# A change to a kernel

A Trainium2 kernel in raw Bass. Each change is traced through the code before it is run; then its result is given, and at the end why.

## The inputs

The reference program's inputs, by name, type and shape:

~~~text
x: float32 [3125, 128]
src: int32 [103125]
dst: int32 [103125]
edge_type_200: int32 [103125]
edge_weight: float32 [103125]
L0_gnn_W_self: float32 [128, 128]
L0_gnn_b_self: float32 [128]
L0_gnn_W_nb: float32 [128, 128]
L0_gnn_b_nb: float32 [128]
L0_gnn_gamma: float32 [128]
L0_gnn_beta: float32 [128]
L1_gnn_mlp_w1: float32 [256, 64]
L1_gnn_mlp_b1: float32 [64]
L1_gnn_mlp_w2: float32 [64, 1]
L1_gnn_mlp_b2: float32 [1]
L1_gnn_conv_w: float32 [128, 128]
L1_gnn_conv_b: float32 [128]
L2_gnn_rel_emb: float32 [200, 128]
L2_gnn_W_lin: float32 [128, 128]
L2_gnn_W_attn: float32 [1, 128]
~~~

## The kernel

This version passes the check below. Parts that the changes do not touch are left out, as marked.

~~~python
from contextlib import ExitStack
import concourse.bass as bass
from concourse import mybir
F32 = mybir.dt.float32
BF16 = mybir.dt.bfloat16
I32 = mybir.dt.int32
ALU = mybir.AluOpType
ACT = mybir.ActivationFunctionType
AX = mybir.AxisListType
P = 128
N = 3125
F = 128
HID = 64
NREL = 200
E = 103125
B = (N + P - 1) // P
SLOT = 64
NG = -(-B // 4)
PB = (B + 1) // 2
BE = 2 * PB
# ... lines 21 to 25 left out
GT = 16
GC = -(-(E + SLOT) // (P * GT))
EP = GC * P * GT
ST = EP // P
# ... lines 30 to 36 left out
def build(nc, x, src, dst, etype, eweight, w_self, b_self, w_nb, b_nb, gamma, beta,
          w1, b1, w2, b2, conv_w, conv_b, rel, w_lin_t, w_attn, out):
    ctx = ExitStack()
    with ctx:
        def sb(name, shape, dt=F32):
            return ctx.enter_context(nc.sbuf_tensor(name, shape, dt))
        def sem(name):
            return ctx.enter_context(nc.semaphore(name))
# ... lines 45 to 48 left out
        STR = sb("STR", [P, 2, 2, B, P])
        stream = STR[:].rearrange("p a q h d -> p (a q h d)")
        T1 = stream[:, 0:B * F].rearrange("p (b f) -> p b f", f=F)
        T2 = stream[:, B * F:2 * B * F].rearrange("p (b f) -> p b f", f=F)
        STC = stream[:, 0:B2 * P].bitcast(BF16).rearrange("p (a x d) -> p a x d", a=2, x=B2)
        TB3 = stream[:, B2 * P:B2 * P + 3 * B * F // 2].bitcast(BF16).rearrange("p (b w f) -> p b w f", w=3, f=F)
        inT = stream[:, 2 * B * F:2 * B * F + 4 * 4 * P].rearrange("p (a n) -> p a n", a=4)
        GB = [stream[:, i * SLOT * HID:(i + 1) * SLOT * HID] for i in range(2)]
        SB = [t.bitcast(BF16).rearrange("p (x d) -> p x d", d=P) for t in
              (stream[:, 2 * SLOT * HID:2 * SLOT * HID + B2 * P // 2], TB[:].rearrange("p b f -> p (b f)"))]
        aggf = AGG[:].rearrange("p b f -> p (b f)")
        QB = aggf[:, 0:B * HID].rearrange("p (b f) -> p b f", f=HID)
        BC = [stream[:, i * 1024:(i + 1) * 1024].bitcast(BF16) for i in range(4)]
        srcE = sb("srcE", [P, BE, SLOT], I32)
        typE = sb("typE", [P, BE, SLOT], I32)
        ewE = sb("ewE", [P, BE, SLOT])
        maskE = sb("maskE", [P, BE, SLOT])
# ... lines 66 to 78 left out
        free = 2 * SLOT * HID + B2 * P // 2
        PG = [t.rearrange("p (t f) -> p t f", f=HID) for t in
              (LO[2][:].rearrange("p a b -> p (a b)").bitcast(F32), LO[3][:].rearrange("p a b -> p (a b)").bitcast(F32),
               stream[:, free:free + GT * HID], aggf[:, B * HID:B * HID + GT * HID])]
# ... lines 83 to 87 left out
        slotI = sb("slotI", [P, SLOT])
# ... lines 89 to 93 left out
        w1_s = sb("w1_s", [F, 2 * HID])
# ... lines 95 to 97 left out
        bias1 = sb("bias1", [P, 2 * HID])
        biasc = sb("biasc", [P, F])
        gam_s = sb("gam_s", [P, F])
        bet_s = sb("bet_s", [P, F])
        wat_s = sb("wat_s", [P, F])
        w2_s = sb("w2_s", [P, HID])
        b2_s = sb("b2_s", [P, 1])
        rel_s = sb("rel_s", [P, 2, F])
        dstS = T2[:, 0:7, :].rearrange("p b f -> p (b f)")[:, 0:HTP].bitcast(I32)
        dnext = AGG[:, 0:7, :].rearrange("p b f -> p (b f)")[:, 0:HT].bitcast(I32)
        ddiff = AGG[:, 7:14, :].rearrange("p b f -> p (b f)")[:, 0:HT]
        dloI = T2[:, 7:14, :].rearrange("p b f -> p (b f)")[:, 0:HTP].bitcast(I32)
        dlo = T1[:, 0:4, :].rearrange("p b f -> p (b f)").bitcast(BF16)[:, 0:HTP]
        dhi = T1[:, 4:8, :].rearrange("p b f -> p (b f)").bitcast(BF16)[:, 0:HTP]
        tmpE = T1[:, 0:13, :].rearrange("p b f -> p (b f)").rearrange("p (b s) -> p b s", s=SLOT)
        tmpI = T2[:, 0:13, :].rearrange("p b f -> p (b f)").bitcast(I32).rearrange("p (b s) -> p b s", s=SLOT)
        bfE = T1[:, 13:20, :].rearrange("p b f -> p (b f)").bitcast(BF16)[:, 0:BE * SLOT].rearrange(
            "p (b s) -> p b s", s=SLOT)
        bfT = T2[:, 13:20, :].rearrange("p b f -> p (b f)").bitcast(BF16)[:, 0:BE * SLOT].rearrange(
            "p (b s) -> p b s", s=SLOT)
        deg = sb("deg", [P, BE])
        tot = sb("tot", [P, B])
        scn = sb("scn", [P, B])
        rowf = sb("rowf", [P, B])
        rowI = sb("rowI", [P, B], I32)
        c1 = sb("c1", [P, BE])
        c2 = sb("c2", [P, BE])
        c3 = sb("c3", [P, BE])
        c4 = sb("c4", [P, BE])
        flagI = sb("flagI", [1, 1], I32)
        bad = sb("bad", [P, 4])
        dinv = sb("dinv", [P, B])
        dis = sb("dis", [P, B])
        stab = sb("stab", [P, 3, B], BF16)
        rtab = sb("rtab", [P, 3, 2], BF16)
        rcol = sb("rcol", [P, 2])
# ... lines 134 to 139 stand in the diff
        gsrc, gdst, gtyp = (t[:].bitcast(I32)[:, 0:ST] for t in (loT, hiT, thT))
        gdstF, gwF, gew = (t.bitcast(F32)[:, 0:ST] for t in (wT[0], wT[2], mT[:]))
        gadj = wT[1].bitcast(I32)[:, 0:ST]
        LOf = [LO[i][:].rearrange("p a b -> p (a b)").bitcast(F32) for i in range(4)]
        gA, gB, gM, gMx = (LOf[0][:, i * P:(i + 1) * P] for i in range(4))
        gG, gO = LOf[1][:, 0:AW], LOf[1][:, AW:2 * AW]
        gPQ = LOf[1][:, 2 * AW:2 * AW + 2 * HID]
        gLow = LOf[2][:, 0:P]
        gc = LOf[2][:, P:P + 16]
        gi = LOf[2][:, P + 16:P + 20].bitcast(I32)
        zeros = stream[:, 0:AR * AW // P]
        p_tab = nc.dram_tensor("p_tab", (B * P, HID), F32).ap()
        p_flat = nc.dram_tensor("p_flat", (EP, HID), F32).ap()
        lo_dram = nc.dram_tensor("lo_dram", (PB, P, P), BF16).ap()
        tl_dram = nc.dram_tensor("tl_dram", (PB, P, P), BF16).ap()
        q_tab = nc.dram_tensor("q_tab", (B * P, HID), F32).ap()
        tab = nc.dram_tensor("tab", (B * P, F), F32).ap()
        acc = nc.dram_tensor("acc", (AR, AW), F32).ap()
        seg = nc.dram_tensor("seg", (AR, 1), F32).ap()
        s_tab = nc.dram_tensor("s_tab", (B * P, 1), F32).ap()
        r_tab = nc.dram_tensor("r_tab", (2 * P, 1), F32).ap()
        strips = nc.dram_tensor("strips", (PB, P, B2 * P), BF16).ap()
        x_loaded = sem("x_loaded")
        dst_loaded = sem("dst_loaded")
        w_loaded = sem("w_loaded")
        idx_loaded = sem("idx_loaded")
# ... lines 166 to 171 stand in the diff
        deg_ready = sem("deg_ready")
        prefix_done = sem("prefix_done")
        row_ready = sem("row_ready")
        src_rows = sem("src_rows")
        ew_rows = sem("ew_rows")
        typ_rows = sem("typ_rows")
        tin_ready = sem("tin_ready")
        tout_ready = sem("tout_ready")
        tout_used = sem("tout_used")
        lo_ready = sem("lo_ready")
        lo_stored = sem("lo_stored")
        col_ready = sem("col_ready")
        col_done = sem("col_done")
        lin_in = sem("lin_in")
        tp_ready = sem("tp_ready")
        inT_ready = sem("inT_ready")
        lin_ready = sem("lin_ready")
        lin_taken = sem("lin_taken")
        pass_in = sem("pass_in")
        hot_full = sem("hot_full")
        chunk_built = sem("chunk_built")
        chunk_saved = sem("chunk_saved")
        spmm_done = sem("spmm_done")
        agg_saved = sem("agg_saved")
        strip_put = [sem(f"strip_put{i}") for i in range(2)]
        strip_got = [sem(f"strip_got{i}") for i in range(2)]
        p_ready = sem("p_ready")
        p_stored = sem("p_stored")
        q_saved = sem("q_saved")
        idx_set = sem("idx_set")
        p_got = [sem(f"p_got{i}") for i in range(4)]
        p_put = [sem(f"p_put{i}") for i in range(4)]
        blk_got = [sem(f"blk_got{i}") for i in range(2)]
        blk_added = sem("blk_added")
        blk_gelu = sem("blk_gelu")
        blk_used = sem("blk_used")
# ... lines 208 to 216 left out
        g_low = sem("g_low")
        g_seg_in = sem("g_seg_in")
        g_seg_set = sem("g_seg_set")
        g_pass_in = sem("g_pass_in")
        g_tab_set = sem("g_tab_set")
        g_sums = sem("g_sums")
        g_col = sem("g_col")
        g_col_set = sem("g_col_set")
        names = ["first"] + [f"wt{i}" for i in range(3)] + [f"pass{i}" for i in range(6)]
        tile_sems = {k: {x: sem(f"{k}_{x}") for x in
                         ("staged", "got", "row", "scaled", "summed", "ready", "added")} for k in names}
        final_ready = sem("final_ready")
        out_stored = sem("out_stored")
        block = ctx.enter_context(nc.Block())
        x_v = x.rearrange("(b p) f -> p b f", p=P)
        out_v = out.rearrange("(b p) f -> p b f", p=P)
        CHUNKS_BEFORE = [0, 2 * NCH, 3 * NCH, None, None]
        def choose(eng, rows, general):
            eng.wait_ge(flag_ready, 1)
            flag = eng.value_load(flagI[0:1, 0:1])
            with eng.If(flag == 1):
                rows()
            with eng.Else():
                general()
        @block.sync
        def _(sp):
            sp.dma_start(dstS[0:HP, 0:HT], dst[0:E, :].rearrange("(p t) o -> p (t o)", p=HP)).then_inc(dst_loaded, 16)
            sp.dma_start(dnext[0:HP, :], dst[1:E + 1, :].rearrange("(p t) o -> p (t o)", p=HP)).then_inc(dst_loaded, 16)
            sp.dma_start(X[:], x_v).then_inc(x_loaded, 16)
            for t, a in ((wself_s[:], w_self), (wnb_s[:], w_nb), (w1_s[:, 0:HID], w1[0:F, :]),
                         (w1_s[:, HID:2 * HID], w1[F:2 * F, :]), (conv_s[:], conv_w), (wlin_s[:], w_lin_t),
                         (bias0[:, 0, :], b_self.broadcast_to([P, F])), (bias0[:, 1, :], b_nb.broadcast_to([P, F])),
                         (bias1[:, HID:2 * HID], b1.broadcast_to([P, HID])), (biasc[:], conv_b.broadcast_to([P, F])),
                         (gam_s[:], gamma.broadcast_to([P, F])), (bet_s[:], beta.broadcast_to([P, F])),
                         (wat_s[:], w_attn.broadcast_to([P, F])), (w2_s[:], w2.broadcast_to([P, HID])),
# ... lines 252 to 257 stand in the diff
                sp.dma_start(lo_dram.rearrange("k d e -> d k e"), bfE.rearrange("p (k q) s -> p k (q s)", q=2)).then_inc(lo_stored, 16)
                sp.wait_ge(lo_ready, 2)
                sp.dma_start(tl_dram.rearrange("k d e -> d k e"), bfT.rearrange("p (k q) s -> p k (q s)", q=2)).then_inc(lo_stored, 16)
                sp.wait_ge(p_ready, 1)
                sp.dma_start(p_tab.rearrange("(b p) f -> p b f", p=P), T1[:, :, 0:HID]).then_inc(p_stored, 16)
                flat = p_flat.rearrange("(c p t) f -> c p (t f)", p=P, t=GT)
                def put(c, u, k):
# ... lines 265 to 270 stand in the diff
                for c in range(GC // 4 * 4, GC):
                    put(c, c % 4, 16 * GT * (c // 4 + 1))
                sp.wait_ge(s_ready, 1)
                lod = lo_dram.rearrange("k (c d) e -> (k c) (d e)", d=CW)
                tld = tl_dram.rearrange("k (c d) e -> (k c) (d e)", d=CW)
                def broadcast(c, u):
                    sp.dma_start(BC[2 * u], lod[bass.ds(c, 1), :].broadcast_to([P, CW * P])).then_inc(bc_got[2 * u], 16)
                    sp.dma_start(BC[2 * u + 1], tld[bass.ds(c, 1), :].broadcast_to([P, CW * P])).then_inc(bc_got[2 * u + 1], 16)
                for u in range(2):
                    broadcast(u, u)
                with sp.Fori(1, NCH // 2) as i:
                    for u in range(2):
                        sp.wait_ge(bc_hot, i * 2 + (u - 1))
                        broadcast(i * 2 + u, u)
                def fetch(g, k, par, first):
                    if not first:
                        sp.wait_ge(spmm_done, k + (g * PB - 1))
                    sp.dma_start(STC[:, par].rearrange("p x d -> p (x d)"),
                                 strips[bass.ds(k, 1)].rearrange("k p n -> p (k n)")).then_inc(strip_got[par], 16)
                sp.wait_ge(strip_put[0], 16 * (PB - PB // 2))
                sp.wait_ge(strip_put[1], 16 * (PB // 2))
                for g in (3, 4):
                    if g == 3:
                        sp.wait_ge(pass_in, g + 1)
                    else:
                        sp.wait_ge(spmm_done, g * PB)
                    fetch(g, 0, 0, True)
                    fetch(g, 1, 1, True)
                    with sp.Fori(1, PB // 2) as m:
                        fetch(g, m * 2, 0, False)
                        fetch(g, m * 2 + 1, 1, False)
                    fetch(g, PB - 1, 0, False)
            def general():
                for t, a in ((gsrc, src), (gdst, dst), (gtyp, etype), (gew, eweight)):
                    sp.dma_start(t, a.rearrange("(p t) o -> p (t o)", p=P)).then_inc(g_loaded, 16)
                sp.wait_ge(g_seg_in, 1)
# ... lines 307 to 317 left out
                sp.dma_start(p_tab.rearrange("(b p) f -> p b f", p=P), T1[:, :, 0:HID]).then_inc(p_stored, 16)
                sp.dma_start(q_tab.rearrange("(b p) f -> p b f", p=P), T1[:, :, HID:2 * HID]).then_inc(p_stored, 16)
# ... lines 320 to 322 left out
                with nc.allow_non_contiguous_dma(reason="columns of the look-ups"):
                    sp.dma_start(s_tab.rearrange("(b p) o -> p (b o)", p=P), c3[:, 0:B]).then_inc(g_col_set, 16)
# ... lines 325 to 327 left out
                sums(5)
            choose(sp, rows, general)
            sp.wait_ge(final_ready, 1)
            sp.dma_start(out_v, T1).then_inc(out_stored, 16)
            sp.wait_ge(out_stored, 16)
        @block.gpsimd
        def _(pool):
            made = [0]
            def made_one(ins):
                made[0] += 1
                ins.then_inc(const_made, 1)
            made_one(pool.iota(T1[:, 8:24, :].rearrange("p b f -> p (b f)").bitcast(I32), [[1, P], [0, CW]], base=0, channel_multiplier=0))
            made_one(pool.iota(slotI[:].bitcast(I32), [[1, SLOT]], base=0, channel_multiplier=0))
            made_one(pool.iota(iotaP[:].bitcast(I32), [[0, 1]], base=0, channel_multiplier=1))
            made_one(pool.memset(ones[:], 1.0))
            pool.wait_ge(const_made, 4)
            made_one(pool.affine_select(out=ident[:], in_=ones[:], compare_op=ALU.is_equal, fill=0.0,
                                        base=0, pattern=[[-1, P]], channel_multiplier=1))
            made_one(pool.affine_select(out=upper[:], in_=ones[:], compare_op=ALU.is_gt, fill=0.0,
                                        base=0, pattern=[[1, P]], channel_multiplier=-1))
            def rows():
                pool.wait_ge(row_ready, 1)
                for arr, dstt, s in ((src, srcE, src_rows), (eweight, ewE, ew_rows), (etype, typE, typ_rows)):
                    for b in range(B):
                        pool.indirect_dma_start(out=dstt[:, b, :], out_offset=None, in_=arr,
                                                in_offset=bass.IndirectOffsetOnAxis(ap=rowI[:, b:b + 1], axis=0)).then_inc(s, 16)
                pool.wait_ge(idx_loaded, 16)
                pool.wait_ge(p_stored, 16)
                def gather(c, u, k, put):
                    if put is not None:
                        pool.wait_ge(p_put[u], put)
                    pool.tensor_copy(idxS[u][:], idxA[:, bass.ds(c, 1), :].rearrange("p c t -> p (c t)")).then_inc(idx_set, 1)
                    pool.wait_ge(idx_set, k)
                    pool.nop(nofuse=True)
                    for t in range(GT):
                        pool.indirect_dma_start(out=PG[u][:, t, :], out_offset=None, in_=p_tab,
                                                in_offset=bass.IndirectOffsetOnAxis(ap=idxS[u][:, t:t + 1], axis=0)).then_inc(p_got[u], 16)
                def slots(b, par, k, used, puts):
                    pool.tensor_copy(idxB[par][:], rowI[:, bass.ds(b, 1)]).then_inc(idx_set, 1)
                    pool.wait_ge(idx_set, k)
                    for u, n in puts:
                        pool.wait_ge(p_put[u], n)
                    if used is not None:
                        pool.wait_ge(blk_used, used)
# ... lines 372 to 394 stand in the diff
                def gather(o, t, i, s):
                    pool.indirect_dma_start(out=o, out_offset=None, in_=t,
                                            in_offset=bass.IndirectOffsetOnAxis(ap=gi[:, i:i + 1], axis=0)).then_inc(s, 16)
                pool.affine_select(out=gLow, in_=ones[:], compare_op=ALU.is_gt, fill=0.0,
                                   base=0, pattern=[[-1, P]], channel_multiplier=1).then_inc(g_low, 1)
                s = tile_sems["first"]
                pool.wait_ge(g_seg_set, 16)
                with pool.Fori(0, ST) as t:
                    pool.wait_ge(s["staged"], t + 1)
                    gate()
                    gather(gc[:, 0:1], seg, 0, s["got"])
                    pool.wait_ge(s["ready"], t + 1)
                    gate()
                    pool.indirect_dma_start(out=seg, out_offset=bass.IndirectOffsetOnAxis(ap=gi[:, 1:2], axis=0),
                                            in_=gc[:, 1:2], in_offset=None).then_inc(s["added"], 16)
                    pool.wait_ge(s["added"], t * 16 + 16)
                    gate()
                def weights(g, tables):
                    s = tile_sems[f"wt{g}"]
                    with pool.Fori(0, ST) as t:
                        pool.wait_ge(s["staged"], t + 1)
                        gate()
                        for o, tb, i in tables:
                            gather(o, tb, i, s["got"])
                def add_rows(g):
                    s = tile_sems[f"pass{g}"]
                    pool.wait_ge(g_tab_set, 32 * (g + 1))
                    with pool.Fori(0, ST) as t:
                        pool.wait_ge(s["staged"], t + 1)
                        gate()
                        gather(gG[:, 0:F], tab, 0, s["got"])
                        pool.wait_ge(s["ready"], t + 1)
                        gate()
                        pool.indirect_dma_start(out=acc, out_offset=bass.IndirectOffsetOnAxis(ap=gi[:, 1:2], axis=0),
                                                in_=gO, in_offset=None, compute_op=ALU.add).then_inc(s["added"], 16)
# ... lines 430 to 434 left out
                weights(1, [(gPQ[:, 0:HID], p_tab, 0), (gPQ[:, HID:2 * HID], q_tab, 1)])
# ... lines 436 to 444 left out
        def _(act):
# ... lines 446 to 463 left out
            def mlp_and_strips():
                def half(k, par, q, stored, gelu=True):
                    if q == 0 and stored is not None:
                        act.wait_ge(strip_put[par], stored)
# ... lines 468 to 472 left out
                    if q == 1:
                        act.wait_ge(chunk_saved, k * CPB + (NCH + CPB))
                        act.dma_start(strips[bass.ds(k, 1)].rearrange("k p n -> p (k n)"),
                                      SB[par].rearrange("p x d -> p (x d)")).then_inc(strip_put[par], 16)
# ... lines 477 to 479 left out
                with act.Fori(1, PB // 2) as i:
# ... lines 481 to 485 left out
            def one_pass(g):
                c0, k0 = CHUNKS_BEFORE[g], g * PB
                def chunks(k, par, first):
                    for c in range(CPB):
                        if c == 0 and not first:
# ... lines 491 to 495 left out
                if g >= 3:
                    with act.Fori(0, PB // 2) as m:
# ... lines 498 to 506 left out
                with act.Fori(1, (PB - 1) // 2) as m:
# ... lines 508 to 535 left out
            def general():
# ... lines 537 to 545 left out
                with act.Fori(0, ST) as t:
                    act.wait_ge(s["row"], t + 1)
                    act.activation(gG[:, 0:HID], gPQ[:, 0:HID], ACT.Gelu).then_inc(s["scaled"], 1)
# ... lines 549 to 562 left out
        def _(pe):
            pe.wait_ge(const_made, 6)
            pe.wait_ge(zeros_made, 2)
            pe.matmul(bank[0][:, 0:B], zero_l, zero_r, start=True, stop=False, skip_group_check=True)
            with pe.Fori(0, HTP // CW // 4) as i:
# ... lines 568 to 618 left out
            def build_chunk(k, c, c0, parts, first):
                pe.wait_ge(hot_full, k * CPB + (c0 + c + 1))
                if not first:
# ... lines 622 to 628 left out
            def one_pass(g):
# ... lines 630 to 639 left out
                def product(k, par, first, some=range(B2)):
                    if some[0] == 0:
                        pe.wait_ge(chunk_saved, k * CPB + (c0 + CPB))
                        if not first:
# ... lines 644 to 648 left out
                def pair(k, par, first, before, first_sums):
                    for c in range(CPB):
                        build_chunk(k, c, c0, parts, first and c < 2)
                        if before:
                            product(k - 1, 1 - par, first_sums, range(B2 * c // CPB, B2 * (c + 1) // CPB))
                if g >= 3:
                    def hop(k, par, got, first):
                        pe.wait_ge(strip_got[par], got)
                        if not first:
# ... lines 658 to 664 left out
                    with pe.Fori(1, PB // 2) as m:
# ... lines 666 to 672 left out
                with pe.Fori(1, (PB - 1) // 2) as m:
# ... lines 674 to 676 left out
            def rows():
# ... lines 678 to 685 left out
                with pe.Fori(0, PB) as k:
# ... lines 687 to 692 left out
                def look_up(c, u, first):
                    pe.wait_ge(bc_hot, c + 1)
                    if not first:
# ... lines 696 to 704 left out
                with pe.Fori(1, NCH // 2) as i:
# ... lines 706 to 711 left out
            def general():
                s = tile_sems["first"]
                with pe.Fori(0, ST) as t:
# ... lines 715 to 717 left out
                def add_rows(g):
                    s = tile_sems[f"pass{g}"]
                    with pe.Fori(0, ST) as t:
# ... lines 721 to 739 left out
        def _(v):
# ... lines 741 to 744 left out
                v.wait_ge(dve_step, n[1] + n[0])
            def tt(o, a, b, op):
                link(v.tensor_tensor(o, a, b, op))
            def ts(o, a, s1, s2, op0, op1=ALU.bypass):
                link(v.tensor_scalar(o, a, s1, s2, op0, op1) if s2 is not None else v.tensor_scalar(o, a, s1, None, op0))
            def red(o, a, op):
                link(v.tensor_reduce(o, a, AX.X, op))
            def bcb(c):
                return c[:, :, None].broadcast_to([P, B, F])
            def row(r):
                return r[:, None, :].broadcast_to([P, B, F])
            cols = [0]
            def ask_column():
                cols[0] += 1
                v.wait_ge(col_done, cols[0])
            def rstd(scale, add):
                n[0] += 1
                v.tensor_scalar(c1[:, 0:B], c1[:, 0:B], scale, add, ALU.mult, ALU.add).then_inc(dve_step, 1)
                v.wait_ge(dve_step, n[1] + n[0])
                v.nop().then_inc(col_ready, 1)
                ask_column()
                link(v.reciprocal(c2[:, 0:B], c2[:, 0:B]))
            def ask(ins):
                link(ins)
                v.nop().then_inc(col_ready, 1)
                ask_column()
            def centred(o, i):
                red(c3[:, 0:B], i, ALU.add)
                ts(c3[:, 0:B], c3[:, 0:B], 1.0 / F, None, ALU.mult)
                tt(o, i, bcb(c3[:, 0:B]), ALU.subtract)
                tt(T2, o, o, ALU.mult)
                red(c1[:, 0:B], T2, ALU.add)
            def norm_in():
                centred(Hn[:], X[:])
                rstd(1.0 / F, LN_EPS)
                link(v.scalar_tensor_tensor(out=Hn[:], in0=Hn[:], scalar=0.0, in1=bcb(c2[:, 0:B]),
# ... lines 781 to 786 stand in the diff
            link(v.tensor_copy(iotaLo[:].rearrange("p a b -> p (a b)"), T1[:, 8:24, :].rearrange("p b f -> p (b f)").bitcast(I32)))
            link(v.tensor_copy(slotI[:], slotI[:].bitcast(I32)))
            link(v.tensor_copy(iotaP[:], iotaP[:].bitcast(I32)))
            ts(halfB[:], iotaP[:], float(SLOT), float(B), ALU.is_ge, ALU.mult)
            link(v.tensor_copy(iotaHi[:], iotaLo[:, 0:VN, :]))
            ts(iotaHi[:, 0:B, :], iotaLo[:, 0:B, :], halfB[:, 0:1], None, ALU.add)
            v.wait_ge(dst_loaded, 32)
            link(v.memset(bad[:], 0.0))
            tt(ddiff[0:HP, :], dnext[0:HP, :], dstS[0:HP, 0:HT], ALU.subtract)
            red(bad[0:HP, 1:2], ddiff[0:HP, :], ALU.min)
            ts(bad[0:HP, 0:1], bad[0:HP, 1:2], 0.0, None, ALU.is_lt)
            ts(dloI[0:HP, 0:HT], dstS[0:HP, 0:HT], P - 1, None, ALU.bitwise_and)
            ts(dstS[0:HP, 0:HT], dstS[0:HP, 0:HT], 7, None, ALU.logical_shift_right)
            link(v.tensor_copy(dlo[0:HP, 0:HT], dloI[0:HP, 0:HT]))
            link(v.tensor_copy(dhi[0:HP, 0:HT], dstS[0:HP, 0:HT]))
            def hist(c, u, wait):
                if wait is not None:
                    v.wait_ge(hist_used, wait)
                v.tensor_tensor(LO[u][0:HP], dlo[0:HP, None, bass.ds(c * CW, CW)].broadcast_to([HP, P, CW]),
                                iotaLo[0:HP], ALU.is_equal)
                v.tensor_tensor(HH[u][0:HP], dhi[0:HP, None, bass.ds(c * CW, CW)].broadcast_to([HP, B, CW]),
                                iotaLo[0:HP, 0:B, :], ALU.is_equal).then_inc(hist_full, 1)
            for u in range(4):
                hist(u, u, None)
            with v.Fori(1, HTP // CW // 4) as i:
                for u in range(4):
                    hist(i * 4 + u, u, i * 4 + (u - 3))
            v.wait_ge(hist_done, 1)
            link(v.memset(deg[:], 0.0))
            v.tensor_copy(deg[:, 0:B], bank[0][:, 0:B]).then_inc(deg_ready, 1)
            v.wait_ge(deg_ready, 1)
            v.wait_ge(prefix_done, 1)
            link(v.tensor_copy(tot[:], bank[1][:, 32:32 + B]))
            link(v.tensor_tensor_scan(scn[:], tot[:], tot[:], 0.0, ALU.add, ALU.bypass))
            tt(scn[:], scn[:], tot[:], ALU.subtract)
            tt(rowf[:], scn[:], bank[1][:, 0:B], ALU.add)
# ... lines 823 to 829 stand in the diff
            n[0] += 1
            v.tensor_tensor(bad[:, 0:1], bad[:, 0:1], bad[:, 2:3], ALU.add).then_inc(dve_step, 1)
            v.wait_ge(dve_step, n[0])
            v.nop().then_inc(bad_ready, 1)
            v.wait_ge(bad_summed, 1)
            v.tensor_scalar(flagI[0:1, 0:1], bank[2][0:1, 0:1], 0.0, None, ALU.is_equal).then_inc(flag_ready, 1)
            tt(maskE[:], slotI[:, None, :].broadcast_to([P, BE, SLOT]), deg[:, :, None].broadcast_to([P, BE, SLOT]), ALU.is_lt)
            v.wait_ge(x_loaded, 16)
            norm_in()
            link(v.tensor_copy(TB[:], Hn[:]))
            turns = [0]
            def turned(fn):
                turns[0] += 1
                v.wait_ge(tout_ready, turns[0])
                for b4 in range(4):
                    w = min(512, PB * P - b4 * 512)
                    fn(slice(b4 * 512, b4 * 512 + w), bank[b4][:, 0:w])
                v.nop().then_inc(tout_used, 1)
            def turn_in():
                v.nop().then_inc(tin_ready, 1)
            def split3(cols, a):
                link(v.tensor_copy(wT[0][:, cols], a))
                tt(rT[:, cols], a, wT[0][:, cols], ALU.subtract)
                link(v.tensor_copy(wT[1][:, cols], rT[:, cols]))
                tt(rT[:, cols], rT[:, cols], wT[1][:, cols], ALU.subtract)
                link(v.tensor_copy(wT[2][:, cols], rT[:, cols]))
            def chunk(k, c, c0, first, weights, parts):
                at = bass.ds(k * P + c * CW, CW)
                u = c % 2
                if not first:
                    v.wait_ge(chunk_built, k * CPB + (c0 + c - 1))
                v.tensor_tensor(HM[u][:], hiT[:, None, at].broadcast_to([P, B2, CW]),
                                iotaLo[:, 0:B2, :], ALU.is_equal).then_inc(dve_step, 1)
                n[0] += 1
                v.tensor_tensor(LO[u][:], loT[:, None, at].broadcast_to([P, P, CW]), iotaLo[:], ALU.is_equal)
                v.wait_ge(dve_step, n[1] + n[0])
                v.tensor_tensor(HW[u][:, 0:parts], HM[u][:, None, :, :].broadcast_to([P, parts, B2, CW]),
                                weights[:, :, None, at].broadcast_to([P, parts, B2, CW]), ALU.mult).then_inc(hot_full, 1)
            def one_pass(g):
                v.nop().then_inc(pass_in, 1)
                if g < 3:
# ... lines 871 to 873 left out
                    with v.Fori(1, PB) as k:
# ... lines 875 to 881 left out
            def linear(o, bias):
                v.nop().then_inc(lin_in, 1)
                for g in range(NG):
# ... lines 885 to 887 left out
                    if bias is None:
                        i = v.tensor_copy(o[:, 4 * g:4 * g + m, :], got)
                    else:
                        i = v.tensor_tensor(o[:, 4 * g:4 * g + m, :], got, bias[:, None, :].broadcast_to([P, m, F]), ALU.add)
# ... lines 892 to 895 left out
            def l0_output():
                tt(A, A, bcb(c4[:, 0:B]), ALU.mult)
                tt(T2, A, A, ALU.mult)
# ... lines 899 to 901 left out
                ts(c2[:, 0:B], c2[:, 0:B], EPS, None, ALU.add)
                link(v.reciprocal(c2[:, 0:B], c2[:, 0:B]))
                tt(A, A, bcb(c2[:, 0:B]), ALU.mult)
# ... lines 905 to 907 left out
                ts(T1, T1, 0.5, None, ALU.mult)
                tt(T2, T1, T1, ALU.mult)
# ... lines 910 to 912 left out
                ts(c2[:, 0:B], c2[:, 0:B], EPS, None, ALU.add)
                link(v.reciprocal(c2[:, 0:B], c2[:, 0:B]))
                tt(T1, T1, bcb(c2[:, 0:B]), ALU.mult)
                centred(T1, T1)
                rstd(1.0 / F, LN_EPS)
                tt(T1, T1, bcb(c2[:, 0:B]), ALU.mult)
                tt(T1, T1, row(gam_s[:]), ALU.mult)
                tt(T1, T1, row(bet_s[:]), ALU.add)
                tt(X[:], X[:], T1, ALU.add)
            def l1_project():
                norm_in()
                link(v.memset(bias1[:, 0:HID], 0.0))
                linear(T1, bias1[:])
                v.nop().then_inc(p_ready, 1)
            def l1_output():
                tt(A, A, TB[:], ALU.add)
                tt(A, A, bcb(dinv[:]), ALU.mult)
                linear(T1, biasc[:])
                tt(X[:], X[:], T1, ALU.add)
            def l2_columns():
                norm_in()
                tt(T1, Hn[:], row(wat_s[:]), ALU.mult)
                red(c3[:, 0:B], T1, ALU.add)
                tt(T2[:, 0, :], rel_s[:, 0, :], wat_s[:], ALU.mult)
                red(rcol[:, 0:1], T2[:, 0, :], ALU.add)
                link(v.memset(rcol[:, 1:2], 0.0))
                tt(T2[0:NREL - P, 1, :], rel_s[0:NREL - P, 1, :], wat_s[0:NREL - P, :], ALU.mult)
# ... lines 940 to 943 left out
            def l3_input():
                norm_in()
                ts(c1[:, 0:B], deg[:, 0:B], 1.0, None, ALU.max)
# ... lines 947 to 949 left out
                ts(c3[:, 0:B], deg[:, 0:B], 1.0, None, ALU.min)
                tt(dis[:], c2[:, 0:B], c3[:, 0:B], ALU.mult)
                tt(TB[:], Hn[:], bcb(dis[:]), ALU.mult)
# ... lines 953 to 957 left out
            def l3_middle():
                tt(A, A, bcb(dis[:]), ALU.mult)
                tt(Hn[:], Hn[:], A, ALU.add)
                tt(TB[:], A, bcb(dis[:]), ALU.mult)
            def l3_output():
                tt(A, A, bcb(dis[:]), ALU.mult)
                tt(Hn[:], Hn[:], A, ALU.add)
                link(v.scalar_tensor_tensor(out=T1, in0=Hn[:], scalar=1.0 / 3.0, in1=X[:], op0=ALU.mult, op1=ALU.add))
                v.nop().then_inc(final_ready, 1)
            def rows():
                v.wait_ge(src_rows, 16 * B)
                link(v.memset(srcE[:, B:BE, :], 0))
                ts(tmpI, srcE[:], P - 1, None, ALU.bitwise_and)
# ... lines 971 to 975 left out
                ts(tmpI, srcE[:], 7, None, ALU.logical_shift_right)
# ... lines 977 to 983 left out
                ts(tmpI, typE[:], P - 1, None, ALU.bitwise_and)
# ... lines 985 to 989 left out
                ts(tmpE, maskE[:], 1.0, BIG, ALU.subtract, ALU.mult)
                tt(wE, ewE[:], maskE[:], ALU.mult)
                tt(wE, wE, tmpE, ALU.add)
                red(c1[:], wE, ALU.max)
                ask(v.tensor_tensor(wE, wE, c1[:, :, None].broadcast_to([P, BE, SLOT]), ALU.subtract))
                tt(wE, wE, maskE[:], ALU.mult)
                turn_in()
                red(c4[:], wE, ALU.add)
                ts(c4[:], c4[:], 1e-30, None, ALU.max)
# ... lines 999 to 1002 left out
                ts(tmpI, typE[:], 7, None, ALU.logical_shift_right)
                link(v.tensor_copy(tmpE, tmpI))
                turn_in()
                turned(lambda c, a: link(v.tensor_scalar(thT[:, c], a, float(B), None, ALU.add)))
                l1_project()
                link(v.tensor_copy(QB, T1[:, :, HID:2 * HID]))
                v.nop().then_inc(q_saved, 1)
                v.wait_ge(p_stored, 16)
                link(v.memset(wE, 0.0))
                def slots(par):
                    return GB[par].rearrange("p (s f) -> p s f", f=HID)
                def half(k, q, got, first):
                    for c in range(4 * q, 4 * q + 4):
                        chunk(k, c, NCH, False, mT[:, None, :], 1)
                    if got is not None:
                        v.wait_ge(blk_got[q], got)
                        v.tensor_tensor(slots(q), slots(q), QB[:, bass.ds(k * 2 + q, 1), :].broadcast_to([P, SLOT, HID]),
                                        ALU.add).then_inc(blk_added, 1)
                    if not first:
                        logits(k * 2 + (q - 1), 1 - q)
                def logits(b, par):
                    v.wait_ge(blk_gelu, b + 1)
                    link(v.tensor_tensor(slots(par), slots(par), w2_s[:, None, :].broadcast_to([P, SLOT, HID]), ALU.mult))
                    link(v.tensor_reduce(wE[:, bass.ds(b, 1), :].rearrange("p b s -> p (b s)"), slots(par), AX.X, ALU.add))
                    v.nop().then_inc(blk_used, 1)
                half(0, 0, 16, True)
                half(0, 1, 16, False)
                n0 = n[0]
                with v.Fori(1, PB - 1) as k:
                    n[1] = (k - 1) * (CPB + 4)
                    half(k, 0, k * 16 + 16, False)
                    half(k, 1, k * 16 + 16, False)
                    assert n[0] - n0 == CPB + 4
                n[1] = 0
                n[0] = n0 + (PB - 2) * (CPB + 4)
                half(PB - 1, 0, 16 * PB, False)
                for c in range(4, CPB):
                    chunk(PB - 1, c, NCH, False, mT[:, None, :], 1)
                logits(B - 1, 0)
                v.nop().then_inc(col_ready, 1)
                ask_column()
                tt(wE, wE, maskE[:], ALU.mult)
                turn_in()
                red(c1[:], wE, ALU.add)
                rstd(1.0, 1.0)
                link(v.tensor_copy(dinv[:], c2[:, 0:B]))
                tt(TB[:], Hn[:], bcb(dinv[:]), ALU.mult)
                turned(split3)
                one_pass(1)
                l1_output()
                l2_columns()
                for tab, col in ((stab, c3[:, 0:B]), (rtab, rcol[:])):
                    for k in range(3):
                        link(v.tensor_copy(tab[:, k, :], col))
                        if k < 2:
                            tt(col, col, tab[:, k, :], ALU.subtract)
                v.nop().then_inc(s_ready, 1)
                def hot(c, u, k, first):
                    for j in range(2):
                        v.wait_ge(bc_got[2 * u + j], k * 16)
                    if not first:
                        v.wait_ge(look_done, c - 1)
                    v.tensor_scalar(LS[2 * u], BC[2 * u], iotaP[:, 0:1], None, ALU.is_equal)
                    v.tensor_scalar(LS[2 * u + 1], BC[2 * u + 1], iotaP[:, 0:1], None, ALU.is_equal).then_inc(bc_hot, 1)
                def pick(c, u, at, step):
                    v.tensor_tensor(HM[u][:, 0:B, :], hiT[:, None, at].broadcast_to([P, B, CW]), iotaHi[:, 0:B, :], ALU.is_equal)
                    v.tensor_tensor(HM[u][:, B:VN, :], thT[:, None, at].broadcast_to([P, 2, CW]), iotaHi[:, B:VN, :],
                                    ALU.is_equal).then_inc(dve_step, 1)
                    v.wait_ge(dve_step, step + 1)
                    v.wait_ge(look_done, c + 1)
                    v.tensor_tensor(VP[:], bank[u][:, 0:CW * VN].rearrange("p (i h) -> p h i", h=VN), HM[u][:, 0:VN, :], ALU.mult).then_inc(dve_step, 1)
                    v.wait_ge(dve_step, step + 2)
                    v.tensor_reduce(rT[:, at], VP[:].rearrange("p h i -> p i h"), AX.X, ALU.add).then_inc(dve_step, 1)
                    v.wait_ge(dve_step, step + 3)
                    v.nop().then_inc(look_used, 1)
                hot(0, 0, 1, True)
                hot(1, 1, 1, True)
                pick(0, 0, bass.ds(0, CW), n[0])
                with v.Fori(1, NCH // 2) as i:
                    hot(i * 2, 0, i + 1, False)
                    pick(i * 2 - 1, 1, bass.ds(i * (2 * CW) - CW, CW), i * 6 + (n[0] - 3))
                    hot(i * 2 + 1, 1, i + 1, False)
                    pick(i * 2, 0, bass.ds(i * (2 * CW), CW), i * 6 + n[0])
                pick(NCH - 1, 1, bass.ds((NCH - 1) * CW, CW), n[0] + 3 * (NCH - 1))
                n[0] += 3 * NCH
                v.nop().then_inc(col_ready, 1)
                ask_column()
                tt(rT[:], rT[:], mT[:], ALU.mult)
# ... lines 1091 to 1105 left out
            def general():
                def tile_loop(steps, body):
                    n0 = n[0]
                    with v.Fori(0, ST) as t:
# ... lines 1110 to 1121 left out
                ts(gc[:, 5:6], iotaP[:], float(B * P), None, ALU.add)
                def first(t):
                    s = tile_sems["first"]
# ... lines 1125 to 1127 left out
                    link(v.tensor_copy(gA, gc[:, 2:3].broadcast_to([P, P])))
                    v.tensor_copy(gB, gc[:, 3:4].broadcast_to([P, P])).then_inc(s["staged"], 1)
                    v.wait_ge(s["row"], t + 1)
                    ts(gM, bank[0][:, 0:P], gc[:, 2:3], None, ALU.is_equal)
                    tt(gMx, gM, gLow, ALU.mult)
                    red(gc[:, 4:5], gMx, ALU.add)
                    ts(gc[:, 4:5], gc[:, 4:5], 0.0, None, ALU.is_equal)
                    tt(gc[:, 6:7], gc[:, 2:3], gc[:, 5:6], ALU.subtract)
                    tt(gc[:, 6:7], gc[:, 6:7], gc[:, 4:5], ALU.mult)
# ... lines 1137 to 1139 left out
                    tt(gMx, bank[1][:, 0:P], gM, ALU.mult)
                    ts(gM, gM, 1.0, BIG, ALU.subtract, ALU.mult)
# ... lines 1142 to 1146 left out
                tile_loop(17, first)
# ... lines 1148 to 1155 left out
                def add_rows(g):
# ... lines 1157 to 1160 left out
                    def tile(t):
# ... lines 1162 to 1165 left out
                        v.tensor_copy(gA, gc[:, 2:3].broadcast_to([P, P])).then_inc(s["staged"], 1)
                        v.wait_ge(s["row"], t + 1)
                        ts(gM, bank[0][:, 0:P], gc[:, 2:3], None, ALU.is_equal)
                        v.wait_ge(s["got"], t * 16 + 16)
                        link(v.tensor_scalar(gG[:, 0:F], gG[:, 0:F], gc[:, 3:4], None, ALU.mult))
# ... lines 1171 to 1177 left out
                ts(c4[:, 0:B], c1[:, 0:B], 1e-30, None, ALU.max)
# ... lines 1179 to 1182 left out
                def wt1(t):
# ... lines 1184 to 1187 left out
                    v.tensor_tensor(gPQ[:, 0:HID], gPQ[:, 0:HID], gPQ[:, HID:2 * HID], ALU.add).then_inc(s["row"], 1)
                    v.wait_ge(s["scaled"], t + 1)
                    tt(gG[:, 0:HID], gG[:, 0:HID], w2_s[:], ALU.mult)
                    red(at(gwF, t), gG[:, 0:HID], ALU.add)
# ... lines 1192 to 1197 left out
                tt(TB[:], Hn[:], bcb(dinv[:]), ALU.mult)
# ... lines 1199 to 1230 left out
def kernel(**inputs):
# ... lines 1232 to 1236 left out
    for k in ("src", "dst", "etype", "eweight"):
        a[k] = np.concatenate([a[k], np.full(EP - E, N if k == "dst" else 0, a[k].dtype)]).reshape(EP, 1)
# ... lines 1239 to 1248 left out
~~~

## The check

Each version is built for the chip and then run in the instruction-level simulator with its race detector on. The run must end, and the outputs must be finite and agree with the reference within bounds. A version can fail by a data race, a semaphore race, a deadlock, NaN or inf, wrong values, a read of memory that it has not written, or a refusal by the build. The simulator fills memory that was never written with NaN and refuses most reads of bytes that still belong to an earlier tile. The race detector takes semaphore waits and drains, with what follows from them, as order. Queue order serves between TensorE's matmuls and transposes, except in the row-tile case below; on another engine it does not order a compute instruction's write after an earlier compute instruction's read, whatever the distance. It also counts as data races, when nothing orders them, two engines on one PSUM bank and 32-partition quadrant, reads included; two matmuls from different row tiles of one tiling mode into one bank and quadrant; and two Pool instructions in which different Q7 cores both read or both write the same 16 partitions, the cores being counted from each operand's start partition. A wait on an engine's compute instruction covers its earlier compute instructions. Most reads of SBUF or PSUM bytes last written under another tensor's name are refused, padding included.

## Change 1, to the kernel above

~~~diff
--- before.py
+++ after.py
@@ -134,6 +134,8 @@
         idxA = sb("idxA", [P, GC, GT], I32)
         idxS = [sb(f"idxS{i}", [P, GT], I32) for i in range(4)]
         idxB = [sb(f"idxB{i}", [P, 1], I32) for i in range(2)]
+        ZW = EP * HID // P // GT
+        zrow = stream[:, 2 * B * F:2 * B * F + ZW]
         zero_l = sb("zero_l", [1, P], BF16)[:]
         zero_r = sb("zero_r", [1, B], BF16)[:]
         bank = [ctx.enter_context(nc.psum_tensor(f"bank{i}", [P, 512], F32)) for i in range(8)]
@@ -166,6 +168,7 @@
         const_made = sem("const_made")
         dve_step = sem("dve_step")
         zeros_made = sem("zeros_made")
+        flat_zeroed = sem("flat_zeroed")
         hist_full = sem("hist_full")
         hist_used = sem("hist_used")
         hist_done = sem("hist_done")
@@ -252,6 +255,9 @@
                          (b2_s[:], b2.broadcast_to([P, 1])), (rel_s[:, 0, :], rel[0:P, :]),
                          (rel_s[0:NREL - P, 1, :], rel[P:NREL, :])):
                 sp.dma_start(t, a).then_inc(w_loaded, 16)
+            sp.wait_ge(zeros_made, 3)
+            sp.dma_start(p_flat.rearrange("(p k n) f -> p k (n f)", p=P, k=GT),
+                         zrow[:, None, :].broadcast_to([P, GT, ZW])).then_inc(flat_zeroed, 16)
             sp.dma_start(idxA[:], src[0:EP, 0:1].rearrange("(c p t) o -> p c (t o)", p=P, t=GT)).then_inc(idx_loaded, 16)
             def rows():
                 sp.wait_ge(lo_ready, 1)
@@ -265,6 +271,7 @@
                     sp.wait_ge(p_got[u], k)
                     sp.dma_start(flat[bass.ds(c, 1), :, :].rearrange("c p f -> p (c f)"),
                                  PG[u].rearrange("p t f -> p (t f)")).then_inc(p_put[u], 16)
+                sp.wait_ge(flat_zeroed, 16)
                 with sp.Fori(0, GC // 4) as i:
                     for u in range(4):
                         put(i * 4 + u, u, i * (16 * GT) + 16 * GT)
@@ -372,23 +379,26 @@
                     pool.nop(nofuse=True)
                     pool.indirect_dma_start(out=GB[par], out_offset=None, in_=p_flat,
                                             in_offset=bass.IndirectOffsetOnAxis(ap=idxB[par][:], axis=0)).then_inc(blk_got[par], 16)
-                def four(m, first):
-                    k = m * 6 + 3
-                    gather(m * 4 + 3, 3, k + 1, None if first else m * 16)
-                    gather(m * 4 + 4, 0, k + 2, m * 16 + 16)
+                def four(m, first, last=False):
+                    k = m * 6 + 4
+                    gather(m * 4 + 4, 0, k + 1, m * 16 + 16)
+                    gather(m * 4 + 5, 1, k + 2, m * 16 + 16)
                     slots(m * 2, 0, k + 3, None if first else m * 2 - 1,
-                          [(u, m * 16 + 16) for u in (0, 1, 2)])
-                    gather(m * 4 + 5, 1, k + 4, m * 16 + 16)
-                    gather(m * 4 + 6, 2, k + 5, m * 16 + 16)
-                    slots(m * 2 + 1, 1, k + 6, None if first else m * 2,
-                          [(3, m * 16 + 16), (0, m * 16 + 32)])
-                for u in range(3):
+                          [(u, m * 16 + 16) for u in range(4)])
+                    gather(m * 4 + 6, 2, k + 4, m * 16 + 16)
+                    if not last:
+                        gather(m * 4 + 7, 3, k + 5, m * 16 + 16)
+                    slots(m * 2 + 1, 1, k + (5 if last else 6), None if first else m * 2,
+                          [(u, m * 16 + 32) for u in (0, 1)])
+                for u in range(4):
                     gather(u, u, u + 1, None)
                 pool.wait_ge(q_saved, 1)
+                m4 = GC // 4 - 1
                 four(0, True)
-                with pool.Fori(1, GC // 4) as m:
+                with pool.Fori(1, m4) as m:
                     four(m, False)
-                slots(B - 1, 0, 6 * (GC // 4) + 4, B - 2, [(u, 16 * (GC // 4 + 1)) for u in range(3)] + [(3, 16 * (GC // 4))])
+                four(m4, False, True)
+                slots(B - 1, 0, 6 * m4 + 10, B - 2, [(u, 16 * (m4 + 2)) for u in range(3)])
             def general():
                 def gate():
                     pool.nop(nofuse=True)
@@ -781,6 +791,7 @@
                                             op0=ALU.max, op1=ALU.mult))
             v.memset(zero_l, 0.0).then_inc(zeros_made, 1)
             v.memset(zero_r, 0.0).then_inc(zeros_made, 1)
+            v.memset(zrow, 0.0).then_inc(zeros_made, 1)
             link(v.memset(dlo, -1.0))
             link(v.memset(dhi, -1.0))
             v.wait_ge(const_made, 3)
@@ -823,7 +834,7 @@
             v.tensor_copy(rowI[:], rowf[:]).then_inc(row_ready, 1)
             red(bad[:, 2:3], deg[:, 0:B], ALU.max)
             ts(bad[:, 2:3], bad[:, 2:3], float(SLOT), None, ALU.is_gt)
-            ts(c3[:, 0:B], slotI[:, 0:B], 2.0 * P * GT, float(P * GT - SLOT), ALU.mult, ALU.add)
+            ts(c3[:, 0:B], slotI[:, 0:B], 2.0 * P * GT, float(2 * P * GT - SLOT), ALU.mult, ALU.add)
             tt(c3[:, 0:B], scn[:], c3[:, 0:B], ALU.is_gt)
             red(bad[:, 3:4], c3[:, 0:B], ALU.max)
             tt(bad[:, 2:3], bad[:, 2:3], bad[:, 3:4], ALU.add)
~~~

### Trace

1. Diff hunks in order.
 - `ZW`, `zrow`: a new view of `stream` at floats 2·B·F and up.
 - New semaphore `flat_zeroed`.
 - SP waits `zeros_made` ≥ 3, then copies broadcast `zrow` into all of `p_flat`.
 - SP waits `flat_zeroed` ≥ 16 before the put loop.
 - Pool: `four` shifts from three gathers ahead to four; the tail, `idx_set` values and `p_put` waits change.
 - Vector: `v.memset(zrow, 0.0)`, a third increment of `zeros_made`.
 - Vector: the flag bound on `scn` rises from P·GT − SLOT to 2·P·GT − SLOT.

2. Sizes. B = 25, PB = 13. GC = ceil(103189/2048) = 51, EP = 104448. ZW = 104448·64/128/16 = 3264. `p_flat` as `(p k n) f` with p=128, k=16 has n=51, and 51·64 = 3264, so the shapes match. `STR` holds 2·2·25·128 = 12800 floats; `zrow` is floats 6400 to 9664, inside. A repeated DMA source is legal. Runs are 13056 B, 8 partitions × 16 per engine, far from 65,535 descriptors. No new SBUF is taken.

3. `zeros_made`: does the third increment upset `pe.wait_ge(zeros_made, 2)`? All three come from Vector memsets in one stream, in the order `zero_l`, `zero_r`, `zrow`, so value 2 means the first two. SP's wait for 3 is met early, since Vector waits on nothing from SP before these printed memsets. No cycle.

4. Pool `idx_set`. The four initial gathers reach 4. `four(0)`: k=4, steps 5, 6, 7 (slots 0), 8, 9, 10 (slots 1). `four(5)`: k=34, 35 to 40. Loop m = 1..10 ends at 70. `four(11, last)`: k=70; 71, 72, 73, then 74, no fourth gather, slots at 75. Final slots: 6·11+10 = 76. The counts agree.

5. Chunks gathered: 0..3; m=0 gives 4..7; m=10 gives 44..47; m=11 gives 48, 49, 50. Total 51. SP puts 0..47 in 12 trips, then 48..50 on u = 0, 1, 2. Reuse: `gather(m*4+4, 0, ..., m*16+16)` needs m+1 puts of that buffer, which cover chunk 4m. At m=11 that is 192, the 12 puts up to chunk 44. No deadlock: each put needs only the gather before it.

6. Do the slots read rows not yet put? The flag admits scn[b] ≤ 4096b + 4032. The last start in block b is at most scn[b+1] ≤ 4096(b+1) + 4032; adding 64 gives (2b+4)·2048, so 2b+4 chunks are needed. Block 2m needs 4m+4: it waits all four u at m·16+16, chunks 0..4m+3. Block 2m+1 needs 4m+6: it adds u 0 and 1 at m·16+32, chunks 4m+4 and 4m+5. Block 24 waits u 0..2 at 208 (13 puts), with u 3 already at 192 from block 22. The new bound and waits fit exactly.

7. `blk_used`: block 2m waits 2m−1, block 2m+1 waits 2m, block 24 waits 23. Each covers `logits` of the block two earlier, the last reader of that `GB`. This closes.

8. Writes to `p_flat`: the zero DMA against the puts. `sp.wait_ge(flat_zeroed, 16)` stands ahead of every put, and the slot gathers wait for puts. Ordered.

9. Now the source of the zero DMA. `zrow` is `stream[:, 6400:9664]`. Who else writes those floats? `inT = stream[:, 2 * B * F:2 * B * F + 4 * 4 * P]` is floats 6400 to 8448, wholly inside `zrow`. `GB[1]` is 4096 to 8192, `SB[0]` starts at 8192, and `TB3` starts at B2·P.

10. Is the DMA's read finished before `GB[1]` is overwritten? Pool's `slots` waits `p_put`; those puts follow SP's `flat_zeroed` wait. Yes for `GB[1]`, whose block-1 gather has `p_put[0]` and `p_put[1]` at 32.

11. Is it finished before `inT` is overwritten? `l1_project` calls `linear(T1, bias1[:])`, which raises `lin_in`; the `tp_ready`/`inT_ready` handshake fills `inT`. The filling lines are left out, but a linear must go through that buffer. Only after that linear does Vector issue `v.nop().then_inc(p_ready, 1)`, and SP waits `p_ready` before it reaches `sp.wait_ge(flat_zeroed, 16)`. So the only waiter on `flat_zeroed` comes after the first-layer projection. The diff adds no other wait on it, and the name is new, so no left-out unchanged line can hold one.

12. Could something else order that read indirectly? SP's issue of the DMA precedes its later DMAs, such as `lo_stored`, which others may wait on. The Trainium skill's DMA page says completion is not FIFO per issuing engine, and that a later k = 1 transfer's semaphore reaching 16 says nothing about an earlier k = 16 one's other 15 engines; so `idx_loaded` does not prove the 26.7 MB zero copy has finished reading. The waits on `lo_ready` and `p_ready` point from Vector to SP, the wrong direction. Nothing printed closes it.

13. Would timing hide it? The copy takes some 75 µs or more and the first linear may come later, but the detector counts order by waits, and an early read of `zrow` against an unordered write to `inT` is a pair without one. If the write did come early, nonzero rows would only be overwritten by the puts; values would probably survive, so the fault shows as a race rather than wrong numbers.

14. Weighing. The gather schedule, index counts, bound, shapes and `zeros_made` all hold. The one open pair is SP's zero DMA reading `stream[6400:8448]` against the linear's write of `inT` in the same bytes, with `flat_zeroed` awaited only past `p_ready`. The forecast is a data race; what remains uncertain is the unprinted writer of `inT` and whether the detector credits SP's later DMA completions.

Verdict before the run: it fails with a data race (chance of passing: 14 in 100).

### Result

The version failed with a data race.

~~~text
RaceCondition: Single-core race (core 0)
WRITE(idxB0) without proper synchronization with prior op READ(idxB0) that updates blk_got0 to 16, but this WRITE only waited on blk_got0 >= 0.
Prior Instruction I-847 :  PL DMACopy out=[dt.float32@STR_set:[[12800, 128], [1, 4096]]] in=[dt.float32@p_flat_set:[[64, 104448], [1, 64]], dt.int32@idxB0_set:[[1, 128], [1, 1]], R[Pool_last_index_845]] queue=qPoolDynamic mode=Copy oob_is_err=True cce_op=AluOpType.bypass single_packet=False ant_dge_precooked=False  update:S[blk_got0]+=16
Current Instruction I-1097 :  PL TensorCopy out=[dt.int32@idxB0_set:[[1, 128], [1, 1]]] in=[dt.int32@rowI_set:R[Pool_tmp_1102][[25, 128], [1, 1]]]  update:S[idx_set]++1
~~~

## Trying a fix

The message sets Pool's copy of block 2's row numbers into `idxB0` (the first write of it in the loop, at m = 1) against the indirect copy of block 0, which reads `idxB0` and brings `blk_got0` to 16. `slots` copies into `idxB[par]` before its own `blk_used` wait. Block 1 passes None for `used`, so no wait up to that copy covers block 0's gather; the `p_put` waits reach only chunks 4 and 5, both now gathered before block 0. The change moved chunk 5's gather ahead of block 0; before, it stood behind it, which likely hid the gap. Step 7 followed `GB`, not `idxB`. A repair can supply a Pool wait for `blk_got[0]` at 16 before the loop. Later reuse is covered: the wait at 2m in block 2m+1 follows Vector's wait for block 2m, and likewise for odd blocks.

~~~diff
--- before.py
+++ after.py
@@ -396,4 +396,5 @@
                 m4 = GC // 4 - 1
                 four(0, True)
+                pool.wait_ge(blk_got[0], 16)
                 with pool.Fori(1, m4) as m:
                     four(m, False)
~~~

Only block 0's gather has raised `blk_got[0]` at that point, so 16 means its index read is over before `idxB0` is rewritten. Its own waits ask for chunks 0 to 3 only, so no cycle arises, and block 2's increment follows the new wait. The risk is a second fault: the zero copy still reads `zrow`, over `inT` and part of `SB[0]`, though the linear ran before this message without a report. Chance of passing: 77 in 100.

The patched version failed with a data race.

~~~text
RaceCondition: Single-core race (core 0)
WRITE(TB) without proper synchronization with prior op READ(TB) that updates strip_put1 to 96, but this WRITE only waited on strip_put1 >= 80. The prior op is SDMA packets on HWDGE queue of Activation (qActDynamicHW) engines 0,1,2,3,4,5,6,7,8,9,10,11,12,13,14,15 (#11 on engine 0).
Prior Instruction I-2132 : ACT DMACopy out=[dt.bfloat16@strips_set:R[Activation_tmp_2130][[6400, 128], [1, 6400]], R64[Activation_bcreg1_lo:Activation_bcreg1_hi]] in=[dt.bfloat16@TB_set:[[6400, 128], [1, 6400]], R64[Activation_bcreg1_lo:Activation_bcreg1_hi]] queue=qActDynamicHW mode=Copy oob_is_err=True cce_op=AluOpType.bypass single_packet=False ant_dge_precooked=True  update:S[strip_put1]+=16
[cut]
~~~

### A second try, on top of the first

The run shows the first fault gone: no line names `idxB0`, and another race that it hid now shows. Activation's sixth odd strip copy, k = 11, reads `TB` as `SB[1]` and brings `strip_put1` to 16·6 = 96. The current instruction is cut; it is likely Vector's `tt(TB[:], Hn[:], bcb(dinv[:]), ALU.mult)` after the logits, the next printed write of `TB`. Its order reaches 80 only, likely through Activation's wait before refilling `SB[1]` for k = 11. No printed wait of Vector names either strip semaphore; SP waits much later. A repair can make Vector wait for `strip_put[1]` at 96, and for `strip_put[0]` at 112 too, since `inT` overlaps `SB[0]` at floats 8192 to 8448 in the next `linear`.

~~~diff
--- before.py
+++ after.py
@@ -1059,4 +1059,6 @@
                 rstd(1.0, 1.0)
                 link(v.tensor_copy(dinv[:], c2[:, 0:B]))
+                v.wait_ge(strip_put[0], 16 * (PB - PB // 2))
+                v.wait_ge(strip_put[1], 16 * (PB // 2))
                 tt(TB[:], Hn[:], bcb(dinv[:]), ALU.mult)
                 turned(split3)
~~~

Both counts are the final ones that SP already waits for, so all strip reads are over before `TB` and the stream are reused, and no later increment races. A deadlock would need a strip copy that Activation issues after this point; the column answers before it likely follow the strips. The larger risk is a third race, such as the zero copy's read of `zrow`, or a writer of `TB` other than the one inferred from the cut text. Chance of passing: 72 in 100.

The patched version passed the check.

The run confirms that the waits on `blk_got[0]` and on the strip semaphores end both reports; not run on a chip. The strip pair went in together, so the wait for `strip_put[0]` is unproven, and the writer of `TB` was a guess at unseen matter. "which likely hid the gap" has no support: before the change no printed wait ahead of block 2's copy reached chunk 5 either. Given up: Pool requesting chunks 8 and 9 while block 0's gather may still run. What orders the `zrow` read before the writer of `inT` rests on lines that are left out.

## Why change 1 failed

By the check's text, waits and drains, with what follows from them, count as order; Pool queue order does not order this copy's write after the indirect DMA's earlier read, so here a wait or an explicit drain must stand ahead of the refill. The `blk_used` wait in `slots` stands below the copy. In the first passing kernel the last `p_put` wait before block 2's copy reaches chunk 4, gathered before `slots(0)`, so no printed wait protected it; why the check passed that kernel is not shown. A DMA's source is free to be overwritten once waits, directly or through what follows from them, show that it has been read; the DMA's full count shows this. Chip harm is unclear.

The trace in hindsight. Right outcome, wrong cause: steps 9 to 14 blamed the `zrow` read against `inT`. The patched version adds no wait on `flat_zeroed` and passes, so that doubt is settled for the checker, by left-out lines or by its crediting of later SP waits. Step 12 is false in saying that `idx_loaded` does not prove the zero copy's read finished. The index load follows that copy on SP's queue, and both have 128 partitions outermost and so use all 16 engines. Within one ring a later packet's write comes after an earlier packet's read, so the full count of `idx_loaded` shows that read to be over. Which wait carries this to the writer of `inT` is not printed.

Step 7 tested `blk_used` for `GB` alone; its numbers hold, but it never asked about `idxB`. Step 14 is false in "The one open pair": `idxB0` was open, and so was the strip copy's read of `TB`, which the trace never looked at.

Step 5, "each put needs only the gather before it", is false: puts also follow `sp.wait_ge(flat_zeroed, 16)`; its lack of deadlock stands.

Step 11 guessed at the unseen `inT` writer.

To carry over. When a change reschedules indirect DMAs, check the small index tile each one reads as well as its destination: a wait or an explicit drain that proves, directly or through a chain, that the old DMA has read its index must stand before the copy that refills it.
